# A change to a kernel

A Trainium2 kernel in raw Bass. Each change is traced through the code before it is run; then its result is given, and at the end why.

## The inputs

From the reference program:

~~~python
kernel_name = 'mk_audio_tower_d4_tok_aud1d256_r4_574c9d'
~~~

The reference program's inputs, by name, type and shape:

~~~text
x: float32 [64, 4000]
L0_attn_Wq: float32 [64, 64]
L0_attn_bq: float32 [64]
L0_attn_Wk: float32 [64, 64]
L0_attn_bk: float32 [64]
L0_attn_Wv: float32 [64, 64]
L0_attn_bv: float32 [64]
L0_attn_Wo: float32 [64, 64]
L0_attn_bo: float32 [64]
L0_ffn_Wr: float32 [64, 8]
L0_ffn_br: float32 [8]
L0_ffn_W1: float32 [8, 64, 128]
L0_ffn_b1: float32 [8, 128]
L0_ffn_W2: float32 [8, 128, 64]
L0_ffn_b2: float32 [8, 64]
L0_ffn_gamma: float32 [64]
L0_ffn_beta: float32 [64]
L1_attn_W_Q: float32 [64, 64]
L1_attn_W_K: float32 [64, 64]
L1_attn_W_V: float32 [64, 64]
L1_ffn_ln1_w: float32 [64]
L1_ffn_ln2_w: float32 [64]
L1_ffn_wq: float32 [64, 64]
L1_ffn_wk: float32 [32, 64]
L1_ffn_wv: float32 [32, 64]
L1_ffn_wo: float32 [64, 64]
L1_ffn_router_w: float32 [8, 64]
L1_ffn_w1: float32 [8, 170, 64]
L1_ffn_w2: float32 [8, 64, 170]
L1_ffn_w3: float32 [8, 170, 64]
L2_attn_W_embed: float32 [3, 192, 64]
L2_attn_b_embed: float32 [3, 192]
L2_attn_W_out: float32 [64, 192]
L2_attn_b_out: float32 [64]
L2_ffn_attention_mask: float32 [8, 1, 1, 1024]
L2_ffn_wr: float32 [64, 1]
L2_ffn_br: float32 [1]
L2_ffn_w1: float32 [64, 256]
L2_ffn_b1: float32 [256]
L2_ffn_w2: float32 [256, 64]
L2_ffn_b2: float32 [64]
L3_attn_Wqkv: float32 [64, 1536]
L3_attn_Wout: float32 [512, 64]
L3_attn_bout: float32 [64]
L3_ffn_gate_w: float32 [64, 8]
L3_ffn_gate_b: float32 [8]
L3_ffn_w1: float32 [8, 64, 256]
L3_ffn_b1: float32 [8, 256]
L3_ffn_w2: float32 [8, 256, 64]
L3_ffn_b2: float32 [8, 64]
~~~

## The kernel

This version passes the check below. Parts that the changes do not touch are left out, as marked.

~~~python
import itertools
import math
from contextlib import ExitStack
import numpy as np
import concourse.bass as bass
from concourse import mybir
F32 = mybir.dt.float32
BF16 = mybir.dt.bfloat16
ALU = mybir.AluOpType
ACT = mybir.ActivationFunctionType
AX = mybir.AxisListType
BATCH, SAMPLES = 64, 4000
C = 64
# ... lines 14 to 16 left out
OFF = T - PT
ROWS = (OFF, PT)
PAIRS = BATCH // 2
# ... lines 20 to 22 left out
TRANSPOSED = ("L2_attn_W_out",)
PER = {
    "att3.const_loaded": 5,
    "att3.yT_ready": 2,
    "att3.qk_ready": 5,
    "att3.qk_done": 5,
    "att0.const_loaded": 8,
    "att0.exp_ready": 4,
    "att0.kept": 2,
# ... lines 32 to 38 stand in the diff
    "att0.stored": 2,
    "att1.const_loaded": 11,
    "att1.exp_ready": 4,
    "att1.kept": 2,
    "att1.loaded": 2,
    "att1.m_done": 2,
    "att1.max_ready": 4,
    "att1.memset_done": 2,
    "att1.qm_ready": 2,
# ... lines 48 to 122 left out
class Program:
    def __init__(self, nc, block):
        self.nc, self.block = nc, block
        self.spare, self.taken, self.gates = [], [], {}
# ... lines 127 to 148 left out
    def one(self):
        self.fired += 1
        return self.sem, self.unit
    def after(self, i, k=None):
        k = self.per - 1 if k is None else k
        return self.sem, (i * self.per + (self.per + k + 2)) * self.unit
# ... lines 155 to 166 left out
    def one(self, u):
        self.fired += 1
        return self.sems[u], 16
    def after(self, n, u):
        return self.sems[u], (n - u) * (8 * self.per) + 16 * self.per + self.start
    def lagging(self, n, u):
        return self.sems[u], (n - u) * (8 * self.per) + 16
class Stage:
    def __init__(self, pr, name):
        self.pr, self.nc, self.name, self.events, self.ctx = pr, pr.nc, name, {}, ExitStack()
        self.before, self.used = pr.last.events if pr.last else {}, []
        self.side = pr.side = "left" if pr.side == "right" else "right"
        pr.last = self
# ... lines 180 to 191 left out
    def event(self, name, dma=False, bodies=1):
        s = self.events[name] = Event(self, name, 16 if dma else 1)
        s.loops = bodies
        return s
# ... lines 196 to 199 left out
    def sb(self, name, shape, dt=F32):
        return self.ctx.enter_context(self.nc.sbuf_tensor(f"{self.name}_{name}", shape, dt, side=self.side))
    def held(self, engine):
        gate = self.pr.gates.get(engine.engine)
        if gate is None:
            gate = self.pr.gates[engine.engine] = self.nc.alloc_semaphore(name=f"held_{len(self.pr.gates)}")
# ... lines 206 to 210 left out
        for _, run in itertools.groupby(enumerate(old), lambda x: x[1] - x[0]):
# ... lines 212 to 222 left out
def bc(ap, n):
    return bass.AP(ap.tensor, ap.offset, [list(x) for x in ap.ap] + [[0, n]])
def bcm(ap, at, n):
    a = [list(x) for x in ap.ap]
    return bass.AP(ap.tensor, ap.offset, a[:at] + [[0, n]] + a[at:])
def load_pair(sp, tile, dram, i, width=C):
    src = dram[bass.ds(i * 2, 2)]
    return [sp.dma_start(tile[:, t, :, :], bass.AP(src.tensor, src.offset + t * OFF * width,
                                                   [[width, PT], [T * width, 2], [1, width]]))
            for t in range(2)]
def store_pair(sp, dram, tile, i, width=C):
    dst = dram[bass.ds(i * 2, 2)]
    return [sp.dma_start(bass.AP(dst.tensor, dst.offset + t * OFF * width,
# ... lines 236 to 238 left out
    def __init__(self, st, rows, groups, bodies=1, name="norm"):
# ... lines 240 to 275 left out
def stage_tokenizer(pr, A, h):
# ... lines 277 to 281 left out
    COLS = PG * BATCH
# ... lines 283 to 285 left out
    with Stage(pr, "tok") as st:
        xs = st.sb("samples", [TAPS, AHEAD, PG, BATCH])
# ... lines 288 to 300 left out
        const_loaded = st.event("const_loaded", dma=True)
        loaded = [st.event(f"loaded{k}", dma=True, bodies=len(range(k, GROUPS, AHEAD))) for k in range(AHEAD)]
# ... lines 303 to 310 left out
        stored = [st.event(f"stored{c}", dma=True) for c in range(len(CHUNKS))]
# ... lines 312 to 316 left out
        block = pr.block
        def load(sp, s):
# ... lines 319 to 322 left out
            sp.dma_start(xs[:, k, :, :], bass.AP(src.tensor, src.offset, [[BATCH, TAPS], [32 * BATCH, PG],
                                                                         [1, BATCH]])).then_inc(
# ... lines 325 to 327 left out
        def store(sp, c):
            q = pairs(c)
            sp.wait_ge(*out_ready.after(c))
            for w2 in range(2):
                n = min(q.stop, Q - w2) - q.start
                dst = h[:, 2 * q.start + w2:2 * q.start + w2 + 1, :]
                sp.dma_start(bass.AP(dst.tensor, dst.offset, [[T * C, BATCH], [2 * C, n], [1, C]]),
                             out[w2 * BATCH:(w2 + 1) * BATCH, q.start:q.start + n, :]).then_inc(
                    *stored[c].one())
        @block.sync
        def _(sp):
            st.begin(sp)
# ... lines 340 to 344 left out
        def _(sp):
            load(sp, 0)
            for half in range(2):
                sp.dma_start(dft[half * 64:(half + 1) * 64, :], A["const_dft"][:, :]).then_inc(*const_loaded.one())
            for s in range(1, GROUPS):
                load(sp, s)
                for c in chunk_at(s, 9):
                    store(sp, c)
        @block.tensor
        def _(pe):
            pe.wait_ge(*st.begun())
            st.held(pe)
            for s in range(GROUPS + 1):
                if s < GROUPS:
# ... lines 359 to 361 left out
                    for q in range(PG):
                        ins = pe.matmul(pI[:, u, q * BATCH:(q + 1) * BATCH], wt[:, k, q, :], xs[:, k, q, :],
# ... lines 364 to 367 left out
                else:
# ... lines 369 to 371 left out
                    for q in range(PG):
                        for w2 in range(2):
                            r = slice(w2 * 64, (w2 + 1) * 64)
                            ins = pe.matmul(pM[r, u, q * 2 * NF:(q + 1) * 2 * NF],
                                            kw[r, u, q * BATCH:(q + 1) * BATCH], dft[r, :], start=True, stop=True)
# ... lines 377 to 416 left out
        def _(v):
# ... lines 418 to 423 left out
            for s in range(SLOTS):
# ... lines 425 to 457 left out
                for c in chunk_at(s, 6):
# ... lines 459 to 465 left out
                    mirror = bass.AP(lo.tensor, lo.offset + NF - 2,
# ... lines 467 to 471 left out
        def _(sp):
            for c in range(len(CHUNKS)):
                if CHUNKS[c][1] + 9 >= GROUPS:
                    store(sp, c)
            for c in range(len(CHUNKS)):
                sp.wait_ge(*stored[c].after(0))
# ... lines 478 to 487 left out
    def __init__(self, st, bodies, name="norm", rows=PT, groups=4, ways=1, about=True):
# ... lines 489 to 563 left out
def streamed(sp, ahead, keep, store, lead=4):
# ... lines 565 to 587 left out
def transpose_rows(pe, dst, src, ident):
    for b in range(2):
        for t in range(2):
            ins = pe.transpose(dst[:, b, t * OFF:t * OFF + ROWS[t]], src[0:ROWS[t], t, b, :],
                               ident[0:ROWS[t], 0:ROWS[t]])
    return ins
def const(sp, signal, dst, src):
    sp.dma_start(dst, src).then_inc(*signal.one())
def row(ap):
    return bass.AP(ap.tensor, ap.offset, [[0, 1]] + [list(x) for x in ap.ap])
def every_row(ap, rows):
    return bass.AP(ap.tensor, ap.offset, [[0, rows]] + [list(x) for x in ap.ap])
class Rank:
# ... lines 601 to 606 left out
    def select(self, v, i, w, sel, chain):
# ... lines 608 to 610 left out
        v.tensor_tensor(self.eq[:, :, :, :], other, own, ALU.is_equal).then_inc(*chain.one())
        v.wait_ge(*chain.latest(i))
        v.tensor_tensor(self.eq[:, :, :, :].rearrange("p g e f -> p g (e f)"),
                        self.eq[:, :, :, :].rearrange("p g e f -> p g (e f)"),
                        bcm(self.earlier[:, :], 1, self.g), ALU.mult).then_inc(*chain.one())
        v.wait_ge(*chain.latest(i))
        v.tensor_tensor(self.gt[:, :, :, :], self.gt[:, :, :, :], self.eq[:, :, :, :], ALU.add).then_inc(
            *chain.one())
        v.wait_ge(*chain.latest(i))
# ... lines 620 to 626 stand in the diff
    STEPS, PERIOD = 8, 4
    WAVES, ROUNDS = 12, 8
    with Stage(pr, "att0") as st:
        norm = HalfNorm(st, bodies=WAVES)
        tail = HalfNorm(st, bodies=WAVES, name="tail")
        F = st.sb("F", [PT, 2, 2, 2, C])
        X = st.sb("X", [PT, 2, 2, 2, C])
        xn = st.sb("xn", [PT, 2, 2, C])
        H1 = st.sb("H1", [PT, 2, 2, 2, C])
# ... lines 636 to 644 left out
        xT = st.sb("xT", [2 * C, 2, T])
        qT = st.sb("qT", [128, 2, 2, T])
        kT = st.sb("kT", [128, PERIOD, 2, T])
        qmT = st.sb("qmT", [128, 2, T])
        V = st.sb("V", [PT, 2, 2, 2 * H, 32])
        M = st.sb("M", [PT, 2, 2, H, 32])
        E = st.sb("E", [PT, 2, 2, 2, H, T])
        OT = st.sb("OT", [128, 2, T])
# ... lines 653 to 659 stand in the diff
        kept = st.transfers("kept", bodies=ROUNDS)
        stored = st.transfers("stored", bodies=ROUNDS)
        names = """xn_ready xT_done xT_ready qk_done k_ready v_done v_ready s_done max_ready m_done qm_ready
            st_done exp_ready o_done OT_ready turned den_ready ob_ready back oT_ready y_done biased h_ready mean_done
            mean_ready"""
# ... lines 665 to 671 stand in the diff
        def ahead(sp, n, u):
            sp.wait_ge(*norm.centered.lagging(n))
            st.held(sp)
            for ins in load_pair(sp, F[:, u, :, :, :], h, n):
                ins.then_inc(*loaded.one(u))
        def keep(sp, n, u):
            sp.wait_ge(*h_ready.lagging(n))
            st.held(sp)
# ... lines 680 to 687 left out
        def _(sp):
            st.begin(sp)
            const(sp, const_loaded, ident[:, :], A["const_ident"])
            const(sp, const_loaded, wq[:, :], A["att0_wq"])
            const(sp, const_loaded, wk[:, :], A["att0_wk"])
            const(sp, const_loaded, wv[:, :], A["att0_wv"])
            const(sp, const_loaded, wo[:, :], A["att0_wo"])
            const(sp, const_loaded, bqk[:, :], A["att0_bqk"])
            const(sp, const_loaded, bv[:, :], every_row(A["att0_bv"], PT))
            const(sp, const_loaded, bo[:, :], every_row(A["L0_attn_bo"], PT))
# ... lines 698 to 704 left out
        def _(sp):
            opened(sp, ahead, keep)
            streamed(sp, ahead, keep, store, 6)
# ... lines 708 to 737 left out
        def _(pe):
# ... lines 739 to 743 left out
            def project(w, n, u, at):
                for b in range(2):
                    r = slice(b * C, (b + 1) * C)
                    ins = pe.matmul(pQ[:, b, at:at + T], w[r, :], xT[r, u % 2, :], start=True, stop=True)
# ... lines 748 to 831 left out
            def post(n, u, step):
# ... lines 833 to 844 left out
                if step == 5:
# ... lines 846 to 848 left out
                    if since(n, 2):
                        pe.wait_ge(*mean_ready.after(n - 2))
# ... lines 851 to 883 left out
            def sums(n, u, step):
                if step == 1 and isinstance(n, int) and n == PAIRS - 1:
                    pe.wait_ge(*h_ready.after(n))
                    pe.wait_ge(*mean_ready.before(n))
# ... lines 888 to 890 left out
        def _(a):
# ... lines 892 to 921 left out
            def take(n):
                a.wait_ge(*mean_done.after(n))
                a.activation(mean[:, bass.ds(n * 2, 2)], pX[:, 256:258], ACT.Copy,
                             scale=1.0 / T).then_inc(*mean_ready.one())
# ... lines 926 to 1002 left out
                if step == 6:
                    tail.spread(v, n, 1e-5)
            waves(v, (pre, proj, front, main, post, ends, nothing), STEPS, PERIOD)
        yield
        @block.sync
        def _(sp):
            nearly(sp, keep, store)
        yield
# ... lines 1011 to 1029 stand in the diff
        ones = st.sb("ones", [B, 128])
        z = st.sb("z", [B, E])
        s1 = st.sb("s1", [B, 1])
        p = st.sb("p", [B, E])
        ld = st.sb("load", [B, E])
        hot = st.sb("hot", [B, 3, E])
        sel = st.sb("sel", [B, E])
        pick = st.sb("pick", [B, 4, E])
        number = st.sb("number", [B, E])
        got = st.sb("got", [B, 4])
        spread = st.sb("spread", [B, 3, B])
        hotT = st.sb("hotT", [E, 3, B])
        rank = Rank(st, B, 1, 2)
        const_loaded = st.event("const_loaded", dma=True)
        memset_done = st.event("memset_done")
        logits = st.event("logits")
# ... lines 1046 to 1049 left out
        expd = st.event("expd")
        hot_ready = st.event("hot_ready")
        hot_turned = st.event("hot_turned")
        hotT_ready = st.event("hotT_ready")
        spread_ready = st.event("spread_ready")
        everywhere = st.event("everywhere")
        biases = st.event("biases")
        w = hot[:, 2, :]
        block, before = pr.block, st.before
# ... lines 1059 to 1066 stand in the diff
            const(sp, const_loaded, b1[:, :], A["ffn0_b1"])
            const(sp, const_loaded, b2[:, :], A["L0_ffn_b2"])
        yield
        yield
        pL = st.psum("pL", [B, 2, E])
# ... lines 1072 to 1080 stand in the diff
            st.held(pe)
            pe.wait_ge(*before["h_ready"].after(PAIRS - 1))
# ... lines 1083 to 1089 stand in the diff
            for k in range(3):
                ins = pe.transpose(pH[:, k, :], hot[:, k, :], ident[0:B, 0:B])
            ins.then_inc(*hot_turned.one())
            pe.wait_ge(*spread_ready.after(0))
            pe.matmul(pG[:, :, :].rearrange("p k b -> p (k b)"), ones[:, :],
                      spread[:, :, :].rearrange("p k b -> p (k b)"), start=True, stop=True).then_inc(
                *everywhere.one())
            pe.wait_ge(*hotT_ready.after(0))
            pe.matmul(pB[:, 0:2, :].rearrange("p k b -> p (k b)"), b1[:, :],
# ... lines 1099 to 1105 stand in the diff
            a.wait_ge(*st.begun())
            st.held(a)
            for k in range(3):
                a.wait_ge(*shifted.after(0, k))
                a.activation(z[:, :], z[:, :], ACT.Exp).then_inc(*expd.one())
        @block.vector
        def _(v):
            v.wait_ge(*st.begun())
            st.held(v)
            def link(ins):
                ins.then_inc(*vec.one())
                v.wait_ge(*vec.latest(0))
            def softmax(k, src, dst, sig):
                link(v.reduce_max(s1[:, :], src, AX.X))
                v.tensor_scalar(z[:, :], src, s1[:, 0:1], None, ALU.subtract).then_inc(*shifted.one())
                v.wait_ge(*expd.after(0, k))
                if k == 2:
                    link(v.tensor_tensor(z[:, :], z[:, :], sel[:, :], ALU.mult))
                link(v.reduce_sum(s1[:, :], z[:, :], AX.X))
# ... lines 1125 to 1132 stand in the diff
            link(v.tensor_scalar(ld[:, :], pL[:, 1, :], float(T), None, ALU.mult))
            link(v.reciprocal(ld[:, :], ld[:, :]))
            link(v.tensor_scalar(ld[:, :], ld[:, :], capacity, 1.0, ALU.mult, ALU.min))
            link(v.tensor_tensor(p[:, :], p[:, :], ld[:, :], ALU.mult))
            softmax(1, p[:, :], w, vec)
            v.wait_ge(*const_loaded.after(0))
            link(rank.select(v, 0, w.rearrange("p (g e) -> p g e", g=1),
                             sel[:, :].rearrange("p (g e) -> p g e", g=1), vec))
            softmax(2, w, w, vec)
# ... lines 1142 to 1145 left out
            for r in range(2):
                v.tensor_tensor(pick[:, r, :], hot[:, r, :], w, ALU.mult)
                ins = v.tensor_tensor(pick[:, 2 + r, :], hot[:, r, :], number[:, :], ALU.mult)
            link(ins)
            link(v.reduce_sum(got[:, :], pick[:, :, :], AX.X))
            link(v.scalar_tensor_tensor(got[:, 2:3], got[:, 2:3], float(E), got[:, 3:4], ALU.mult, ALU.add))
            v.tensor_tensor(spread[:, :, :], bcm(ident[0:B, 0:B], 1, 3), bc(got[:, 0:3], B), ALU.mult).then_inc(
                *spread_ready.one())
# ... lines 1154 to 1165 stand in the diff
def stage_ffn0(pr, A, h, extra, gates, chosen):
    E, F = EXPERTS, 128
    STEPS, PERIOD, WAVES = 4, 8, 16
    with Stage(pr, "ffn0") as st:
        norm = HalfNorm(st, bodies=WAVES)
        Fi = st.sb("F", [PT, PERIOD, 2, 2, C])
        xn = st.sb("xn", [PT, 4, 2, 2, C])
        H1 = st.sb("H1", [PT, 2, 2, 2, C])
# ... lines 1174 to 1190 left out
        const_loaded = st.event("const_loaded", dma=True)
# ... lines 1192 to 1202 left out
        block, before = pr.block, st.before
# ... lines 1204 to 1211 left out
        def weights_of(sp, n, u):
# ... lines 1213 to 1217 left out
            for b in range(2):
                e = sp.value_load(chosen[0:1, bass.ds(n * 2 + b, 1)], min_val=0, max_val=E * E - 1)
                sp.dma_start(W[:, u, b, :], A["ffn0_pairs"][bass.ds(e, 1)].rearrange(
# ... lines 1221 to 1234 left out
        def _(sp):
            st.begin(sp)
            for n in range(2):
                ahead(sp, n, n)
            const(sp, const_loaded, ident[:, :], A["const_ident"])
            const(sp, const_loaded, gamma[:, :], every_row(A["L0_ffn_gamma"], PT))
            const(sp, const_loaded, beta[:, :], every_row(A["L0_ffn_beta"], PT))
# ... lines 1242 to 1248 left out
        def _(sp):
            sp.wait_ge(*before["vec"].after(0))
            for i in range(6):
                slot(sp, i, i % PERIOD)
            with sp.Fori(0, 3) as j:
                for v in range(PERIOD):
                    slot(sp, j * PERIOD + (6 + v), (6 + v) % PERIOD)
            for i in range(30, PAIRS + 1):
                slot(sp, i, i % PERIOD)
        @block.gpsimd
        def _(g):
# ... lines 1260 to 1275 left out
            def main(n, u, step):
                if step == 0:
# ... lines 1278 to 1281 left out
                    g.tensor_tensor(w2[:, u % 2, :, :, :],
                                    W[:, u % 2, :, 2 * F:2 * F + 2 * C].rearrange("p b (k c) -> p b k c", k=2),
                                    bc(gates[:, bass.ds(n, 1), :, :].rearrange("p o b k -> p (o b) k"), C),
# ... lines 1285 to 1379 left out
        def _(v):
# ... lines 1381 to 1391 left out
            def proj(n, u, step):
                if step == 2:
                    if since(n, 2):
                        v.wait_ge(*yT_ready.after(n - 2))
                    v.tensor_copy(own[:, u % 2, :], extra[:, bass.ds(n, 1), :].rearrange(
# ... lines 1397 to 1437 left out
        def _(sp):
            for i in range(PAIRS + 1, PAIRS + 3):
                slot(sp, i, i % PERIOD)
        yield
        @block.sync
        def _(sp):
            for i in range(PAIRS + 3, PAIRS + 5):
                slot(sp, i, i % PERIOD)
            for n in (PAIRS - 2, PAIRS - 1):
                sp.wait_ge(*stored.after(n, n % 2))
LOW = T + PT
def stage_retention1(pr, A, h):
    STEPS, WAVES, ROUNDS = 4, 6, 8
    with Stage(pr, "ret1") as st:
# ... lines 1452 to 1465 left out
        const_loaded = st.event("const_loaded", dma=True)
# ... lines 1467 to 1475 left out
        block, before = pr.block, st.before
# ... lines 1477 to 1492 left out
        def _(sp):
            st.begin(sp)
            cl = const_loaded
            const(sp, cl, ident[:, :], A["const_ident"])
            const(sp, cl, w[:, :, :], A["ret1_w"].rearrange("c (k f) -> c k f", k=5))
            for b in range(2):
                const(sp, cl, cs[b * C:(b + 1) * C, :, :], A["const_rope64"].rearrange("s c t -> c s t"))
            const(sp, cl, decay[:, :], A["const_decay"])
        yield
        @block.sync
        def _(sp):
            sp.wait_ge(*before["stored"].after(0, 0))
            sp.wait_ge(*before["stored"].after(1, 1))
            opened(sp, ahead, keep)
# ... lines 1507 to 1513 left out
        def _(sp):
            streamed(sp, ahead, keep, store, 5)
# ... lines 1516 to 1539 left out
        def _(pe):
# ... lines 1541 to 1570 left out
            def main(n, u, step):
                if step == 0:
# ... lines 1573 to 1575 left out
                    for t in range(2):
                        for b in range(2):
                            r = slice(b * C, (b + 1) * C)
                            out, at = ((slice(0, T), 0), (slice(T, LOW), OFF))[t]
                            ins = pe.matmul(pS[:, b, out], qkT[r, 1, at:at + PT], qkT[r, 0, at:T], start=True,
# ... lines 1581 to 1652 left out
        def _(sp):
            nearly(sp, keep, store)
        yield
        @block.sync
        def _(sp):
            closed(sp, store, stored)
def stage_attention1(pr, A, h, hx_dram, flatT_dram, mix_dram):
# ... lines 1660 to 1662 left out
    E = EXPERTS
    STEPS, PERIOD, WAVES = 8, 4, 12
    with Stage(pr, "att1") as st:
# ... lines 1666 to 1679 left out
        wr = st.sb("wr", [2 * C, 2 * E])
        ln = st.sb("ln", [2 * C, 2])
        cs = st.sb("cos_sin", [128, 2, T])
        ones = st.sb("ones", [128, 1])
# ... lines 1684 to 1693 left out
        of = st.sb("of", [PT, 4 * H, D])
# ... lines 1695 to 1707 left out
        const_loaded = st.event("const_loaded", dma=True)
# ... lines 1709 to 1724 left out
        block, before = pr.block, st.before
# ... lines 1726 to 1735 left out
        def store(sp, n, u):
# ... lines 1737 to 1742 left out
            sp.dma_start(flatT_dram[bass.ds(n, 1), :, :].rearrange("o c t -> (o c) t"),
                         flT[:, u, :]).then_inc(*handed_on.one(u))
        def store_mix(sp, n, u):
            sp.wait_ge(*mixT_ready.after(n))
            st.held(sp)
            sp.dma_start(mix_dram[bass.ds(n * 2, 2), :, :].rearrange("b e t -> (b e) t"),
                         mixT[:, u, :]).then_inc(*mix_stored.one(u))
        @block.sync
        def _(sp):
            st.begin(sp)
            cl = const_loaded
            const(sp, cl, ident[:, :], A["const_ident"])
            const(sp, cl, cs[:, :, :], A["const_rope16"].rearrange("s c t -> c s t"))
            const(sp, cl, mask[:, 0, :], A["const_maskQ"])
            const(sp, cl, mask[:, 1, :], A["const_maskK"])
            const(sp, cl, wqk[:, :, :], A["att1_wqk"].rearrange("c (k f) -> c k f", k=4))
            const(sp, cl, wv[:, :], A["att1_wv"])
            const(sp, cl, wo[:, :], A["att1_wo"])
            const(sp, cl, wr[:, :], A["att1_wr"])
            const(sp, cl, ln[:, :], A["att1_ln"])
            const(sp, cl, ones[:, :], A["att1_ones"])
            const(sp, cl, ties[:, :], every_row(A["const_ties"], PT))
        yield
        @block.sync
        def _(sp):
            sp.wait_ge(*before["stored"].after(0, 0))
            sp.wait_ge(*before["stored"].after(1, 1))
            for n in range(2):
                ahead(sp, n, n)
                keep(sp, n, n)
# ... lines 1773 to 1846 left out
        def _(pe):
# ... lines 1848 to 1852 left out
            def turned_rows(dst, src):
                for t in range(2):
                    ins = pe.transpose(dst[:, t * OFF:t * OFF + ROWS[t]], src[0:ROWS[t], t, :],
# ... lines 1856 to 2018 left out
            def last(n, u, step):
                if step == 1:
# ... lines 2021 to 2024 left out
                    for t in range(2):
                        ins = pe.matmul(pX[0:PT, t * 2 * E:(t + 1) * 2 * E], flT[:, u % 2, t * OFF:t * OFF + PT],
                                        wr[:, :], start=True, stop=True)
# ... lines 2028 to 2093 left out
        def _(v):
# ... lines 2095 to 2110 left out
            def rotate(n, k):
# ... lines 2112 to 2115 left out
                else:
                    v.wait_ge(*k_ready.before(n))
                    v.scalar_tensor_tensor(turn[:, k, 0, :, :], pQ[:, :, 0:T], ones[:, 0:1],
# ... lines 2119 to 2200 left out
        def _(sp):
            for n in (PAIRS - 4, PAIRS - 3):
                store(sp, n, n % 2)
                keep(sp, n + 2, n % 2)
                store_mix(sp, n - 2, n % 2)
        yield
        @block.sync
        def _(sp):
            for n in (PAIRS - 2, PAIRS - 1):
                store(sp, n, n % 2)
                store_mix(sp, n - 2, n % 2)
            for n in (PAIRS - 2, PAIRS - 1):
                store_mix(sp, n, n % 2)
            for n in (PAIRS - 2, PAIRS - 1):
                sp.wait_ge(*stored.after(n, n % 2))
                sp.wait_ge(*handed_on.after(n, n % 2))
                sp.wait_ge(*mix_stored.after(n, n % 2))
# ... lines 2218 to 2232 left out
        self.st = st
# ... lines 2234 to 2258 left out
def stage_experts1(pr, A, h, hx_dram, flatT_dram, mix_dram):
    E, NCH = EXPERTS, 12
    with Stage(pr, "moe1") as st:
# ... lines 2262 to 2273 left out
        const_loaded = st.event("const_loaded", dma=True)
# ... lines 2275 to 2285 left out
        block, before = pr.block, st.before
        def load_x(sp, n, u):
            sp.wait_ge(*gate_done.lagging(n))
            st.held(sp)
            src = flatT_dram[bass.ds(n, 1), :, :]
            own = mix_dram[bass.ds(n * 2, 2), :, :]
            sp.dma_start(x[:, u, :], src.rearrange("o c t -> (o c) t")).then_inc(*x_loaded.one(u))
            for b in range(2):
                rows = slice(b * C, (b + 1) * C)
                sp.dma_start(share[rows, u, :, :].rearrange("c e t -> c (e t)"),
                             bass.AP(own.tensor, own.offset + b * E * T, [[0, C], [1, E * T]])
# ... lines 2297 to 2308 left out
        def _(sp):
            st.begin(sp)
            for half in range(2):
                rows = slice(half * C, (half + 1) * C)
                const(sp, const_loaded, w1[rows, :, :], A["w1_chunks"].rearrange("c (n f) -> c n f", f=128))
                const(sp, const_loaded, w3[rows, :, :], A["w3_chunks"].rearrange("c (n f) -> c n f", f=128))
            const(sp, const_loaded, w2[:, :, :], A["w2_chunks"].rearrange("(n p) c -> p n c", p=128))
            const(sp, const_loaded, ident[:, :], A["const_ident"])
        yield
        @block.sync
        def _(sp):
            sp.wait_ge(*before["stored"].after(0, 0))
            sp.wait_ge(*before["stored"].after(1, 1))
            sp.wait_ge(*before["handed_on"].after(0, 0))
            sp.wait_ge(*before["handed_on"].after(1, 1))
            sp.wait_ge(*before["mix_stored"].after(0, 0))
            sp.wait_ge(*before["mix_stored"].after(1, 1))
            for n in range(2):
                load_x(sp, n, n)
                load_h(sp, n, n)
# ... lines 2329 to 2333 left out
        def _(sp):
            with sp.Fori(0, PAIRS // 2 - 2) as j:
                for u in range(2):
                    n = j * 2 + u
                    load_x(sp, n + 2, u)
                    store(sp, n, u)
                    load_h(sp, n + 2, u)
        @block.gpsimd
        def _(g):
            g.wait_ge(*st.begun())
            st.held(g)
            def front(n, u):
                g.wait_ge(*x_loaded.after(n, u))
                g.wait_ge(*gate_done.lagging(n))
                st.held(g)
                g.tensor_tensor(xe[:, u, :, :], share[:, u, :, :], bcm(x[:, u, :], 1, E), ALU.mult).then_inc(
                    *xe_ready.one())
            def main(n, u, ahead):
                ahead()
            pipelined(g, front, main)
# ... lines 2354 to 2410 left out
        def _(a):
            a.wait_ge(*st.begun())
            st.held(a)
            def front(n, u, k):
                a.wait_ge(*gate_done.after(n, k))
                a.activation(sl[:, k % 3, :, :], pH[:, k % 3, :, 0:T], ACT.Silu).then_inc(*silu_ready.one())
            def main(n, u, ahead):
                for step in range(NCH):
                    ahead(step)
                    if step == 6:
                        a.wait_ge(*y_done.after(n))
                        a.activation(yT[:, :], pY[:, 0:T], ACT.Copy).then_inc(*yT_ready.one())
            pipelined(a, front, main, steps=NCH)
# ... lines 2424 to 2444 left out
        def _(sp):
            for n in (PAIRS - 4, PAIRS - 3):
                load_x(sp, n + 2, n % 2)
                store(sp, n, n % 2)
                load_h(sp, n + 2, n % 2)
        yield
        @block.sync
        def _(sp):
            for n in (PAIRS - 2, PAIRS - 1):
                store(sp, n, n % 2)
            for n in (PAIRS - 2, PAIRS - 1):
                sp.wait_ge(*stored.after(n, n % 2))
def stage_attention2(pr, A, h):
# ... lines 2458 to 2463 left out
    with Stage(pr, "att2") as st:
# ... lines 2465 to 2487 left out
        const_loaded = st.event("const_loaded", dma=True)
# ... lines 2489 to 2500 left out
        def parts(dram, n):
            d = dram[bass.ds(n * 2, 2)]
            return [(j, r, bass.AP(d.tensor, d.offset + (j * TH + r.start) * C,
                                   [[C, r.stop - r.start], [T * C, 2], [1, C]]))
                    for j in range(HEADS) for r in (slice(0, EVEN), slice(EVEN, TH))]
        block, before = pr.block, st.before
# ... lines 2507 to 2511 left out
        def store(sp, n, u):
            sp.wait_ge(*h_ready.after(n))
            st.held(sp)
            for j, r, dst in parts(h, n):
                sp.dma_start(dst, H1[r, u, j, :, :]).then_inc(*stored.one(u))
        @block.sync
        def _(sp):
            st.begin(sp)
            cl = const_loaded
            const(sp, cl, ident[:, :], A["const_ident"])
            const(sp, cl, we[:, :, :, :], A["L2_attn_W_embed"].rearrange("n (k w) c -> w n k c", k=2))
            const(sp, cl, be[:, :, :], A["att2_be"].rearrange("w (n k) -> w n k", k=2))
            const(sp, cl, wo[:, :, :], A["L2_attn_W_outT"].rearrange("(k w) c -> w k c", k=2))
            const(sp, cl, bo[:, :], every_row(A["L2_attn_b_out"], TH))
        yield
        @block.sync
        def _(sp):
            sp.wait_ge(*before["stored"].after(0, 0))
            sp.wait_ge(*before["stored"].after(1, 1))
            for n in range(2):
                ahead(sp, n, n)
# ... lines 2533 to 2540 left out
        def _(sp):
            for n in range(2, 6):
                ahead(sp, n, n % 2)
            with sp.Fori(0, (PAIRS - 6) // 2) as j:
                for u in range(2):
                    n = j * 2 + u
                    ahead(sp, n + 6, u)
                    store(sp, n, u)
            for n in range(PAIRS - 6, PAIRS - 4):
                store(sp, n, n % 2)
# ... lines 2551 to 2580 left out
        def _(pe):
# ... lines 2582 to 2585 left out
            for hd in range(HEADS):
                for b in range(2):
                    r = slice(b * C, (b + 1) * C)
                    at = slice(hd * C, (hd + 1) * C)
                    for k in range(2):
                        w = we[:, hd, k, :]
                        first, last = k == 0, k == 1
                        pe.matmul(pX[r, at], w, w, start=first, stop=last)
                    for k in range(2):
                        w = we[:, hd, k, :]
                        first, last = k == 0, k == 1
                        pe.matmul(pA[r, at], w, wo[:, k, :], start=first, stop=last)
# ... lines 2598 to 2643 left out
            def ends(n, u, step):
# ... lines 2645 to 2651 left out
                if step == 3:
# ... lines 2653 to 2656 left out
                    for b in range(2):
                        for hd in range(HEADS):
                            g = b * HEADS + hd
                            at = (2 * hd + b) * C
                            ins = pe.matmul(pO[:, at:at + C], PTr[:, g * TH:(g + 1) * TH],
# ... lines 2662 to 2759 left out
        def _(sp):
            for n in (PAIRS - 4, PAIRS - 3):
                store(sp, n, n % 2)
        yield
        @block.sync
        def _(sp):
            closed(sp, store, stored)
def stage_depths2(pr, A, h):
    F, KEEP = 256, int(0.5 * T) - 1
    STEPS, WAVES, ROUNDS = 5, 6, 8
    with Stage(pr, "mod2") as st:
# ... lines 2771 to 2780 left out
        wr = st.sb("wr", [2 * C, PT])
        br = st.sb("br", [PT, 1])
# ... lines 2783 to 2795 left out
        const_loaded = st.event("const_loaded", dma=True)
# ... lines 2797 to 2805 left out
        block, before = pr.block, st.before
# ... lines 2807 to 2822 left out
        def _(sp):
            st.begin(sp)
            cl = const_loaded
            const(sp, cl, ident[:, :], A["const_ident"])
            for b in range(2):
                r = slice(b * C, (b + 1) * C)
                const(sp, cl, w1[r, :], A["L2_ffn_w1"])
                const(sp, cl, wr[r, :], A["wr_wide"])
            const(sp, cl, b1[:, :], A["mod2_b1"])
            const(sp, cl, w2[:, :, :], A["L2_ffn_w2"].rearrange("(k f) c -> f k c", k=2))
            const(sp, cl, b2[:, :], A["mod2_b2"])
            const(sp, cl, br[:, :], every_row(A["mod2_br"], PT))
            const(sp, cl, ties[:, :, :], A["const_order"])
        yield
        @block.sync
        def _(sp):
            sp.wait_ge(*before["stored"].after(0, 0))
            sp.wait_ge(*before["stored"].after(1, 1))
            opened(sp, ahead, keep)
# ... lines 2842 to 2849 left out
        def _(sp):
            streamed(sp, ahead, keep, store, 5)
# ... lines 2852 to 2883 left out
        def _(pe):
# ... lines 2885 to 2899 left out
            def proj(n, u, step):
                if step == 2:
# ... lines 2902 to 2905 left out
                    for b in range(2):
                        r = slice(b * C, (b + 1) * C)
                        ins = pe.matmul(pW[:, b, 0:T], wr[r, :], xT[r, :], start=True, stop=True)
# ... lines 2909 to 2944 left out
        def _(a):
# ... lines 2946 to 2956 left out
            def proj(n, u, step):
                if step == 2:
# ... lines 2959 to 2962 left out
                    a.activation(W[:, u, :, :], pW[:, :, 0:T], ACT.Identity, bias=br[:, 0:1]).then_inc(
# ... lines 2964 to 3021 left out
        def _(sp):
            nearly(sp, keep, store)
        yield
        @block.sync
        def _(sp):
            closed(sp, store, stored)
def stage_attention3(pr, A, h):
# ... lines 3029 to 3034 left out
    with Stage(pr, "att3") as st:
# ... lines 3036 to 3059 left out
        Z = st.sb("Z", [PT, 2, 2, 2, T])
# ... lines 3061 to 3065 left out
        const_loaded = st.event("const_loaded", dma=True)
# ... lines 3067 to 3082 left out
        block, before = pr.block, st.before
# ... lines 3084 to 3099 left out
        def _(sp):
            st.begin(sp)
            cl = const_loaded
            const(sp, cl, ident[:, :], A["const_ident"])
            const(sp, cl, wo[:, :, :], A["L3_attn_Wout"].rearrange("(k n) c -> n k c", k=HP))
            const(sp, cl, wT[:, :, :, :], A["att3_WT"].rearrange("(p k n) c -> n p k c", p=3, k=HP))
            const(sp, cl, bo[0:C, :], A["L3_attn_bout"].rearrange("(c o) -> c o", o=1))
            const(sp, cl, diag[:, :, :], A["const_self"])
        yield
        @block.sync
        def _(sp):
            sp.wait_ge(*before["stored"].after(0, 0))
            sp.wait_ge(*before["stored"].after(1, 1))
            opened(sp, ahead, keep)
# ... lines 3114 to 3120 left out
        def _(sp):
            streamed(sp, ahead, keep, store, 4)
# ... lines 3123 to 3156 left out
        def _(pe):
# ... lines 3158 to 3161 left out
            for hp in range(HP):
                at = slice(hp * C, (hp + 1) * C)
                for b in range(2):
                    o = slice(b * C, (b + 1) * C)
                    for c in range(2):
                        r = slice(c * D, (c + 1) * D)
                        pe.matmul(pQ[o, c, at], wT[r, 0, hp, :], wT[r, 1, hp, :], start=True, stop=True)
                    for c, bank in ((0, pX), (1, pO)):
                        r = slice(c * D, (c + 1) * D)
                        ins = pe.matmul(bank[o, at], wT[r, 2, hp, :], wo[r, hp, :], start=True, stop=True)
# ... lines 3172 to 3358 left out
        def _(v):
# ... lines 3360 to 3372 left out
            for c, bank in ((0, pX), (1, pO)):
                at = slice(c * C, (c + 1) * C)
                v.tensor_scalar(wqk[:, :].rearrange("p (k n) -> p k n", k=HP)[:, :, at],
                                pQ[:, c, 0:HP * C].rearrange("p (k n) -> p k n", k=HP), SCALE, None, ALU.mult)
                ins = v.tensor_copy(wvo[:, :].rearrange("p (k n) -> p k n", k=HP)[:, :, at],
# ... lines 3378 to 3459 left out
        def _(sp):
            nearly(sp, keep, store)
        yield
        @block.sync
        def _(sp):
            closed(sp, store, stored)
def stage_switch3(pr, A, h, mix_dram, out):
    E, F = EXPERTS, 256
    NCH = E * 2
    ROOM = max(1, math.ceil(1.25 * BATCH * T / E))
# ... lines 3470 to 3472 left out
    with Stage(pr, "sw3") as st:
# ... lines 3474 to 3504 left out
        Z = st.sb("Z", [2 * C, 2, T])
        acc = st.sb("acc", [2 * C, 2, T])
        ok = st.sb("ok", [2 * C, T])
        const_loaded = st.event("const_loaded", dma=True)
# ... lines 3509 to 3522 left out
        block, before = pr.block, st.before
# ... lines 3524 to 3533 left out
        def spread(sp, n, u):
            own = mix_dram[bass.ds(n * 2, 2), :, :]
# ... lines 3536 to 3542 left out
            for b in range(2):
                sp.dma_start(share[b * C:(b + 1) * C, u, :, :].rearrange("c e t -> c (e t)"),
                             bass.AP(own.tensor, own.offset + b * E * T, [[0, C], [1, E * T]])
# ... lines 3546 to 3552 left out
        def _(sp):
            st.begin(sp)
            cl = const_loaded
            const(sp, cl, ident[:, :], A["const_ident"])
            for b in range(2):
                const(sp, cl, w1[b * C:(b + 1) * C, :, :], A["L3_ffn_w1T"].rearrange("c (n f) -> c n f", f=128))
            const(sp, cl, b1[:, :], A["b1_columns"])
            const(sp, cl, w2[:, :, :], A["L3_ffn_w2"].rearrange("e (k f) c -> f (e k) c", k=2))
            const(sp, cl, b2[:, :], A["sw3_b2"])
            const(sp, cl, wg[:, :], A["sw3_wg"])
            const(sp, cl, bg[:, :], every_row(A["sw3_bg"], PT))
            const(sp, cl, upto_f[:, :], A["const_upto"])
            const(sp, cl, first[:, :], every_row(A["const_first"], PT))
        yield
        @block.sync
        def _(sp):
            sp.wait_ge(*before["stored"].after(0, 0))
            sp.wait_ge(*before["stored"].after(1, 1))
            for n in range(2):
                ahead(sp, n, n % 2)
# ... lines 3573 to 3640 left out
        def _(pe):
# ... lines 3642 to 3646 left out
            def gate(n, u, x):
# ... lines 3648 to 3659 left out
                if s == 1:
                    pe.wait_ge(*xT_ready.after(n))
                    st.held(pe)
                    for t in range(2):
                        at = slice(t * 2 * E, (t + 1) * 2 * E)
                        ins = pe.matmul(pX[0:PT, at], xT[:, u, t * OFF:t * OFF + PT], wg[:, :], start=True,
# ... lines 3666 to 3763 left out
        def _(v):
# ... lines 3765 to 3782 left out
            def gate(n, u, x):
# ... lines 3784 to 3786 left out
                if s == 1:
                    logits = pX[0:PT, 0:4 * E].rearrange("p (g e) -> p g e", g=4)
                    v.wait_ge(*l_done.after(n))
                    v.tensor_tensor(raw[:, :, :], logits, bcm(bg[:, :], 1, 4), ALU.add).then_inc(*l_raw.one())
# ... lines 3791 to 3827 left out
            def shared(n, u, e):
# ... lines 3829 to 3833 left out
                dst = Z[:, e % 2, :] if e else acc[:, u % 2, :]
                v.scalar_tensor_tensor(dst, pY[:, e % 2, 0:T], b2[:, e:e + 1], share[:, u % 2, e, :], ALU.add,
# ... lines 3836 to 3873 left out
        def _(sp):
            for n in (PAIRS - 2, PAIRS - 1):
                sp.wait_ge(*stored.after(n, n % 2))
def joined(stages):
    last = iter(())
    for stage in stages:
        next(stage)
        next(last, None)
        next(stage)
        next(last, None)
        next(stage)
        last = stage
    for _ in range(2):
# ... lines 3887 to 3899 stand in the diff
                      stage_router0(pr, A, mean, extra, gates, chosen), stage_ffn0(pr, A, h, extra, gates, chosen),
                      stage_retention1(pr, A, h), stage_attention1(pr, A, h, hx, flatT, mix),
                      stage_experts1(pr, A, h, hx, flatT, mix), stage_attention2(pr, A, h), stage_depths2(pr, A, h),
                      stage_attention3(pr, A, h), stage_switch3(pr, A, h, mix, out))
            joined(stages)
    nc.clear_and_free_semaphores(pr.taken + [pr.begun] + list(pr.gates.values()))
    nc.all_engine_barrier()
    if MISCOUNTED:
        raise ValueError(f"events per iteration differ from PER: {MISCOUNTED}")
# ... lines 3909 to 3985 left out
def kernel(**inputs):
# ... lines 3987 to 4055 left out
    A = {k[3:]: nc.dram_tensor(k, a.shape, _mybir.dt.from_np(a.dtype), kind="ExternalInput").ap()
         for k, a in arrays.items()}
    out = nc.dram_tensor("out", (BATCH, T, C), F32, kind="ExternalOutput").ap()
# ... lines 4059 to 4061 left out
~~~

## The check

Each version is built for the chip and then run in the instruction-level simulator with its race detector on. The run must end, and the outputs must be finite and agree with the reference within bounds. A version can fail by a data race, a semaphore race, a deadlock, NaN or inf, wrong values, a read of memory that it has not written, or a refusal by the build. The simulator fills memory that was never written with NaN and refuses most reads of bytes that still belong to an earlier tile.

## Change 1, to the kernel above

~~~diff
--- before.py
+++ after.py
@@ -32,7 +32,6 @@
     "att0.loaded": 2,
     "att0.m_done": 2,
     "att0.max_ready": 4,
-    "att0.mean_stored": 2,
     "att0.qm_ready": 2,
     "att0.s_done": 4,
     "att0.st_done": 4,
@@ -620,7 +619,7 @@
         v.reduce_sum(self.rank[:, :, :], self.gt[:, :, :, :], AX.X).then_inc(*chain.one())
         v.wait_ge(*chain.latest(i))
         return v.tensor_scalar(sel, self.rank[:, :, :], float(self.k), None, ALU.is_lt)
-def stage_attention0(pr, A, h, mean_dram):
+def stage_attention0(pr, A, h, mean):
     H, D = 4, 16
     DV = D + 1
     ROOM = 128 // H
@@ -653,7 +652,6 @@
         rden = st.sb("rden", [PT, 4 * H])
         ob = st.sb("ob", [PT, 4 * H, D], BF16)
         oT = st.sb("oT", [2 * C, T])
-        mean = st.sb("mean", [2 * C, 2 * PAIRS])
         const_loaded = st.event("const_loaded", dma=True)
         memset_done = st.event("memset_done")
         loaded = st.transfers("loaded", bodies=ROUNDS)
@@ -665,7 +663,6 @@
         (xn_ready, xT_done, xT_ready, qk_done, k_ready, v_done, v_ready, s_done, max_ready, m_done, qm_ready,
          st_done, exp_ready, o_done, OT_ready, turned, den_ready, ob_ready, back, oT_ready, y_done, biased, h_ready,
          mean_done, mean_ready) = (st.event(x, bodies=WAVES) for x in names.split())
-        mean_stored = st.event("mean_stored", dma=True)
         def nothing(n, u, step):
             pass
         block, before = pr.block, st.before
@@ -1011,19 +1008,12 @@
         @block.sync
         def _(sp):
             closed(sp, store, stored)
-            sp.wait_ge(*mean_ready.after(PAIRS - 1))
-            for b in range(2):
-                dst = mean_dram[:, b:b + 1]
-                sp.dma_start(bass.AP(dst.tensor, dst.offset, [[BATCH, C], [2, PAIRS]]),
-                             mean[b * C:(b + 1) * C, :].rearrange("c (n k) -> c n k", k=2)[:, :, b],
-                             allow_slow_non_contiguous=True).then_inc(*mean_stored.one())
-            sp.wait_ge(*mean_stored.after(0))
-def stage_router0(pr, A, mean_dram, extra, gates, chosen):
+def stage_router0(pr, A, mean, extra, gates, chosen):
     capacity = float(math.ceil(BATCH * T * 1.25 / EXPERTS))
     E, B, F = EXPERTS, BATCH, 128
     with Stage(pr, "route") as st:
-        mT = st.sb("mean", [C + 1, B])
-        wr = st.sb("wr", [C + 1, E])
+        wr = st.sb("wr", [2 * C, E])
+        br = st.sb("br", [1, E])
         ident = st.sb("ident", [128, 128])
         b1 = st.sb("b1", [E, F])
         b2 = st.sb("b2", [E, C])
@@ -1059,8 +1049,9 @@
         @block.sync
         def _(sp):
             st.begin(sp)
-            const(sp, const_loaded, wr[0:C, :], A["L0_ffn_Wr"])
-            const(sp, const_loaded, wr[C:C + 1, :], row(A["L0_ffn_br"]))
+            for b in range(2):
+                const(sp, const_loaded, wr[b * C:(b + 1) * C, :], A["L0_ffn_Wr"])
+            const(sp, const_loaded, br[:, :], row(A["L0_ffn_br"]))
             const(sp, const_loaded, rank.earlier[:, :], every_row(A["const_earlier"], B))
             const(sp, const_loaded, number[:, :], every_row(A["const_number"], B))
             const(sp, const_loaded, ident[:, :], A["const_ident"])
@@ -1072,9 +1063,6 @@
         pG = st.psum("pG", [128, 3, B])
         pH = st.psum("pH", [E, 3, B])
         pB = st.psum("pB", [128, 3, B])
-        @block.sync
-        def _(sp):
-            const(sp, const_loaded, mT[0:C, :], mean_dram[:, :])
         @block.tensor
         def _(pe):
             pe.wait_ge(*st.begun())
@@ -1083,7 +1071,12 @@
             pe.wait_ge(*before["mean_ready"].after(PAIRS - 1))
             pe.wait_ge(*const_loaded.after(0))
             pe.wait_ge(*memset_done.after(0))
-            pe.matmul(pL[:, 0, :], mT[:, :], wr[:, :], start=True, stop=True).then_inc(*logits.one())
+            for b in range(2):
+                r, at = slice(b * C, (b + 1) * C), slice(b * PAIRS, (b + 1) * PAIRS)
+                pe.matmul(pL[at, 0, :], mean[r, :].rearrange("c (n k) -> c n k", k=2)[:, :, b], wr[r, :], start=True,
+                          stop=False)
+                ins = pe.matmul(pL[at, 0, :], ones[0:1, 0:PAIRS], br[:, :], start=False, stop=True)
+            ins.then_inc(*logits.one())
             pe.wait_ge(*probs.after(0))
             pe.matmul(pL[:, 1, :], ones[:, 0:B], p[:, :], start=True, stop=True).then_inc(*loads.one())
             pe.wait_ge(*hot_ready.after(0))
@@ -1099,7 +1092,7 @@
                       hotT[:, 0:2, :].rearrange("p k b -> p (k b)"), start=True, stop=True)
             for b in range(2):
                 ins = pe.matmul(pB[b * C:(b + 1) * C, 2, 0:PAIRS], b2[:, :],
-                                hotT[:, 2, :].rearrange("p (n b) -> p b n", b=2)[:, b, :], start=True, stop=True)
+                                hotT[:, 2, :].rearrange("p (b n) -> p b n", b=2)[:, b, :], start=True, stop=True)
             ins.then_inc(*biases.one())
         @block.scalar
         def _(a):
@@ -1125,8 +1118,7 @@
                 link(v.reciprocal(s1[:, :], s1[:, :]))
                 v.tensor_scalar(dst, z[:, :], s1[:, 0:1], None, ALU.mult).then_inc(*sig.one())
                 v.wait_ge(*sig.latest(0))
-            v.memset(ones[:, :], 1.0)
-            v.memset(mT[C:C + 1, :], 1.0).then_inc(*memset_done.one())
+            v.memset(ones[:, :], 1.0).then_inc(*memset_done.one())
             v.wait_ge(*logits.after(0))
             softmax(0, pL[:, 0, :], p[:, :], probs)
             v.wait_ge(*loads.after(0))
@@ -1154,12 +1146,13 @@
             v.wait_ge(*hot_turned.after(0))
             v.tensor_copy(hotT[:, :, :], pH[:, :, :]).then_inc(*hotT_ready.one())
             v.wait_ge(*everywhere.after(0))
-            v.tensor_copy(gates[:, :, :, :], pG[:, 0:2, :].rearrange("p k (n b) -> p n b k", b=2))
-            v.tensor_copy(chosen[0:1, :], pG[0:1, 2, :])
+            v.tensor_copy(gates[:, :, :, :], pG[:, 0:2, :].rearrange("p k (b n) -> p n b k", b=2))
+            v.tensor_copy(chosen[0:1, :].rearrange("p (n b) -> p b n", b=2),
+                          pG[0:1, 2, :].rearrange("p (b n) -> p b n", b=2))
             v.wait_ge(*biases.after(0))
             for b in range(2):
                 v.tensor_copy(extra[:, :, 2 * b:2 * b + 2],
-                              pB[:, 0:2, :].rearrange("p k (n b) -> p n b k", b=2)[:, :, b, :])
+                              pB[:, 0:2, :].rearrange("p k (b n) -> p n b k", b=2)[:, :, b, :])
             link(v.tensor_copy(extra[:, :, 4], pB[:, 2, 0:PAIRS]))
         yield
         yield
@@ -3887,13 +3880,13 @@
         next(last, None)
 def build(nc, A, out):
     h = nc.dram_tensor("h_stream", [BATCH, T, C], F32, kind="Internal").ap()
-    mean = nc.dram_tensor("token_mean", [C, BATCH], F32, kind="Internal").ap()
     hx = nc.dram_tensor("stream_attended1", [BATCH, T, C], F32, kind="Internal").ap()
     flatT = nc.dram_tensor("normed1", [PAIRS, 2 * C, T], F32, kind="Internal").ap()
     mix = nc.dram_tensor("mixing1", [BATCH, EXPERTS, T], F32, kind="Internal").ap()
     with (nc.sbuf_tensor("ffn0_extra", [128, PAIRS, 5], F32) as extra,
           nc.sbuf_tensor("ffn0_gates", [128, PAIRS, 2, 2], F32) as gates,
-          nc.sbuf_tensor("ffn0_chosen", [1, BATCH], mybir.dt.int32) as chosen):
+          nc.sbuf_tensor("ffn0_chosen", [1, BATCH], mybir.dt.int32) as chosen,
+          nc.sbuf_tensor("token_mean", [2 * C, BATCH], F32) as mean):
         with nc.Block() as block:
             pr = Program(nc, block)
             stages = (stage_tokenizer(pr, A, h), stage_attention0(pr, A, h, mean),
~~~

### Trace

1. Hunks, in order.
   - `PER` loses `att0.mean_stored`.
   - `stage_attention0` takes `mean` as an argument.
   - The stage's own `mean` tile goes.
   - The event `mean_stored` goes.
   - The sync tail with two stores to `mean_dram` goes. In the router, `mT` [C+1, B] goes, `wr` becomes [2C, E] and `br` [1, E] is new.
   - Router constants: two loads of `wr`, one of `br`.
   - The sync load of `mT` goes.
   - The one logits matmul becomes four, in `pL[0:32, 0, :]` and `pL[32:64, 0, :]`.
   - `hotT` is read as `(b n)`.
   - The memset of row C of `mT` goes; `memset_done` moves to the memset of `ones`.
   - `gates`, `chosen` and `extra` read `(b n)`.
   - `build` swaps the DRAM `token_mean` for an SBUF [128, 64] tensor.

2. Does the `const_loaded` count of the router still match? Before: `wr`, its bias row, `earlier`, `number`, `ident`, `b1`, `b2` and `mT`, eight. After: two for `wr`, then `br`, `earlier`, `number`, `ident`, `b1`, `b2`, again eight. `pe.wait_ge(*const_loaded.after(0))` therefore covers both halves of `wr` and `br`. The count is the same as in the passing code.

3. Does any wait on `mean_stored` survive? Its event, its increments and its only wait `sp.wait_ge(*mean_stored.after(0))` all leave together, as does the `PER` entry. The removed block also held a sync wait on `mean_ready`. Whether `st.begin` of `ffn0` depended on that for reuse of att0's bytes lies in omitted lines, so nothing is concluded from it. `mean` itself now lives outside any stage and is not reused.

4. Who writes `mean` before the router reads it? `take(n)` writes `mean[:, bass.ds(n * 2, 2)]` from `pX[:, 256:258]` and increments `mean_ready`. Trip 0 writes columns 0 and 1, trip 15 columns 30 and 31, trip 31 columns 62 and 63. The PE executes `pe.wait_ge(*before["mean_ready"].after(PAIRS - 1))` before the first matmul. ScalarE is strict FIFO by the Trainium skill ("PSUM — Partial Sum Buffer"), and the increment sits on the activation, so the last one covers the earlier ones. All 128 partitions and 64 columns are written. This read is ordered.

5. Are the indices of the new logits right? For `b=0`, the stationary operand is `mean[0:64]` viewed `c n k`, column `k=0`: 32 columns 0, 2, ..., 62. The removed store used the same `[:, :, b]` on rows `b*C`, with destination offset b and step 2. Row n of `pL` is batch 2n. For `b=1`, rows 64..127, columns 1, 3, ..., 63, output partition 32+n is batch 2n+1. Contraction is 64 on both operands with equal start partitions, 0 or 64. The mapping is batch 2n+b at row 32b+n.

6. Does the new order carry through? Softmax and rank act per row. The load matmul sums all 64 rows, which does not depend on order. `spread` multiplies the identity by `got`, so column 32b+n of `pG` is batch 2n+b. `gates` is read `p k (b n) -> p n b k`, correct. `chosen` puts column 32b+n at 2n+b through the two rearranges: n=0,b=1 goes from 32 to 1; n=31,b=1 from 63 to 63. `extra` takes `[:, :, b, :]` of the same view. `hotT[:, 2, :]` as `(b n)` gives pair n at column n for rows `b*C`. All agree.

7. Is `ones` written before the PE reads `ones[0:1, 0:PAIRS]`? `v.memset(ones[:, :], 1.0).then_inc(*memset_done.one())` and `pe.wait_ge(*memset_done.after(0))` close that. Its shape [64, 128] holds the slice.

8. Accumulation bits. `b=0`: `start=True` on partitions 0..31, then the bias with `start=False`. `b=1`: the same on 32..63. The clears are per bank and quadrant, so the second `start=True` in quadrant 1 leaves quadrant 0 alone. Each bias matmul finds the bits of its columns set and adds. The later `pL[:, 1, :]` with `start=True` clears bits and leaves the data of column block 0. The arithmetic is sound if the four writes happen one after another.

9. Do the four writes happen one after another? The row tile follows from where the operands start. `b=0` main: rows 0..63, output quadrant 0. `b=0` bias: contraction 1 at row 0, output quadrant 0; its rows lie within the first matmul's row strips, so the two share part of the array. `b=1` main: `mean[64:128]` and `wr[64:128]`, row tile starting at 64, output `pL[32:64, 0, :]`. `b=1` bias: `ones[0:1, ...]` and `br[:, :]`, row tile starting at 0, output again `pL[32:64, 0, :]`. These two matmuls use disjoint row strips and write the same bank, the same quadrant and the same E columns, with no instruction between them.

10. Does anything order that pair? Only `ins.then_inc(*logits.one())` on the last matmul exists; no wait stands between them. The Trainium skill ("TensorE: Matmul & The Clock Gate") says matmuls on different row groups run concurrently, about 4 ns apart, though they complete in program order. "PSUM — Partial Sum Buffer" says different row tiles must not access one bank at the same time, that software must synchronise them, and that two such writes of one tiling mode into one bank × quadrant were measured to collide. The two here have contractions of 64 and 1, so whether they count as one tiling mode is not settled; the general statement covers them regardless. The bias also accumulates onto what the other row tile writes.

11. Is the same pattern elsewhere in the passing code? The tokenizer writes `pM[r, u, ...]` from rows `r`, so its two row tiles land in different quadrants. Attention 3 has two row tiles `r` by `c`, and splits them over `((0, pX), (1, pO))` and over `pQ[o, c, at]`, keeping different row tiles apart where quadrants coincide. The old logits matmul had one row span of 65 with the bias as row 64. The printed code therefore gives no precedent for the `b=1` pair.

12. Legality and space. Starts 0 and 64 for rows and 0 and 32 for columns are allowed. Outputs are fp32 in PSUM. The outer tensor adds 256 bytes per partition for the other stages; the total cannot be formed.

13. Weighing: the counts, the permutation and the reads of `mean` close. What remains is the `b=1` pair into `pL[32:64, 0, :]` from row tiles 64 and 0 with no wait between, an access conflict inside one PSUM bank and quadrant. The forecast is a race report at that pair, with some doubt over whether the detector accepts queue order on the PE for matmuls of different contraction sizes.

Verdict before the run: it fails with a data race (chance of passing: 39 in 100).

### Result

The version failed with a semaphore race.

~~~text
SemaphoreRace: SP (I-4331) clears semaphore 140:att0_tail_total from 34 to 0 but is not ordered after these increments of it, which may then land after it:
  DVE (I-4149) (incremented it to 34)
~~~

## Trying a fix

The message says that SP, at I-4331, clears `att0_tail_total` from 34 to 0, unordered after the increment by DVE, I-4149, that made it 34. `tail` is attention 0's second `HalfNorm`; its total likely feeds the token mean. SP's last att0 block runs `closed(sp, store, stored)`, then the later clear, likely in `st.begin` of `ffn0`. Stores need `h_ready`, which precedes the mean, so they need not cover the tail. Change 1 removed `sp.wait_ge(*mean_ready.after(PAIRS - 1))` with the stores it guarded; only PE kept such a wait, in the router, and that does not hold SP. The repair must order SP after the last mean. The old place, behind `closed`, does so before the next stage is begun, and needs no DRAM copy.

~~~diff
--- before.py
+++ after.py
@@ -1009,4 +1009,5 @@
         def _(sp):
             closed(sp, store, stored)
+            sp.wait_ge(*mean_ready.after(PAIRS - 1))
 def stage_router0(pr, A, mean, extra, gates, chosen):
     capacity = float(math.ceil(BATCH * T * 1.25 / EXPERTS))
~~~

The wait returns to where the passing kernel had it, so SP again follows the last `take` and, through it, the tail's increments. It adds no increment, so no `PER` count moves, and no space. Attention 0 does not wait on the router, so no cycle arises. The remaining risk is the `b=1` matmul pair of steps 9 and 10, which the first message may have hidden; the patch leaves that pair in place. A pass is likely. Chance of passing: 83 in 100.

The patched version passed the check.

The run confirms that the single wait closes the reported race; the patched version was not run on a chip. It cures that fault and keeps the mean in SBUF, but SP gives up clearing ahead of the last mean. "Stores need `h_ready`" rests on left-out lines of attention 0, as does the chain from the tail's total to the mean. The body of `st.begin` is left out too, so the place of the clear is inferred. By the loop in `joined`, the router's `st.begin` stands ahead of the block with `closed`; "before the next stage is begun" therefore holds for `ffn0`, not for the router. The pass does not settle the `b=1` matmul pair.

## Why change 1 failed

The deciding rule comes from the message: a clear must be ordered after every earlier increment of the semaphore. Before the change, the removed wait in the sync block gave SP that order, likely by way of DVE's `tail` work, `mean_done` and `mean_ready`.

On a chip the engines run independently (the Trainium skill, "Trainium Architecture — The Big Picture"), so a late increment could leave the cleared semaphore at a wrong count for a later user. Whether the timing ever allows that was not run.

The trace in hindsight. Step 3 stopped short. It noted that "the removed block also held a sync wait on `mean_ready`" and then asked only about reuse of att0's bytes in `ffn0`, concluding nothing. It never asked whether SP clears att0's semaphores under that order. `nc.clear_and_free_semaphores(...)`, the `spare` and `taken` lists, and the per-stage events show that semaphores are cleared and suggest that they are recycled between stages. That was enough to suspect a clear left unordered.

Steps 9, 10 and 13 forecast a conflict between the row tiles at 64 and 0 in `pL[32:64, 0, :]`. The patched version has the same pair and passed, so the checker does not object. That settles nothing for a chip: "PSUM — Partial Sum Buffer" says different row tiles must not access one bank at the same time, but its measured collision is for row tiles of one tiling mode, and whether this pair is in one mode is left open here. Step 8's arithmetic depends on that order too. Step 13's claim that only this pair remained was false, because the order lost in step 3 was still open, and the run failed with a semaphore race instead of the forecast data race.

To carry over. When removed code takes its waits with it, ask for each wait what else its engine later does under that order, clears of semaphores included; a wait on the same event by another engine replaces it only where the first engine is itself ordered after that wait.
